# A change to a kernel

A Trainium2 kernel in Tile. Each change is traced through the code before it is run; then its result is given, and at the end why.

## The inputs

The reference program's inputs, by name, type and shape:

~~~text
x: float32 [64, 256, 256]
adj: float32 [64, 256, 256]
L0_gnn_theta: float32 [256, 256]
L0_gnn_W_h: float32 [256, 256]
L0_gnn_W_t: float32 [256, 256]
L0_gnn_b_t: float32 [256]
L0_ffn_W_ih: float32 [1024, 256]
L0_ffn_W_hh: float32 [1024, 256]
L0_ffn_b_ih: float32 [1024]
L0_ffn_b_hh: float32 [1024]
L0_ffn_W_lin: float32 [2, 256]
L0_ffn_b_lin: float32 [2]
L0_ffn_fw_att: float32 [1, 256]
L0_ffn_bw_att: float32 [1, 256]
L1_gnn_W: float32 [256, 256]
L1_gnn_b: float32 [256]
L1_ffn_Wt: float32 [1024, 256]
L1_ffn_bt: float32 [1024]
L1_ffn_sl_cvx: float32 [1024, 8]
L1_ffn_of_cvx: float32 [1024, 8]
L1_ffn_sl_ccv: float32 [1024, 8]
L1_ffn_of_ccv: float32 [1024, 8]
L1_ffn_alpha: float32 [1024]
L1_ffn_Wc: float32 [256, 1024]
L1_ffn_bc: float32 [1024]
L1_ffn_Wg: float32 [256, 1024]
L1_ffn_bg: float32 [1024]
L1_ffn_Wd: float32 [1024, 256]
L1_ffn_bd: float32 [256]
~~~

## The kernel

This version passes the check below. Parts that the changes do not touch are left out, as marked.

~~~python
import math
from contextlib import ExitStack
import concourse.bass as bass
import concourse.tile as tile
from concourse import mybir
from concourse.masks import make_identity
from concourse._compat import with_exitstack
F32 = mybir.dt.float32
F32R = mybir.dt.float32r
BF16 = mybir.dt.bfloat16
I16 = mybir.dt.int16
I32 = mybir.dt.int32
# ... lines 13 to 16 left out
PSUM = bass.MemoryType.PSUM
DRAM = bass.MemoryType.DRAM
P = 128
# ... lines 20 to 30 left out
RANKS = [rank for rank, count in RANK_COUNTS for _ in range(count)]
# ... lines 32 to 34 left out
HINGES = HRANKS[0]
BIG = 1e30
TINY = 1e-12
class Plan:
    class Op:
        def __init__(self, engine, cost, run, needs, at, takes, gives, moved):
# ... lines 41 to 43 left out
            self.ready, self.after, self.behind = 0.0, [], []
            for op in needs:
                op.after.append(self)
    def __init__(self, bufs, far, landing):
        self.bufs, self.far, self.landing = bufs, far, landing
        self.ops, self.last = [], {}
    def add(self, engine, cost, run, needs=(), at=0.0, takes=(), gives=(), moved=0.0, line=None):
        op = self.Op(engine, cost, run, needs, at, takes, gives, moved)
        if line is not None:
            if line in self.last:
                self.last[line].behind.append(op)
# ... lines 55 to 57 left out
        self.ops.append(op)
        return op
    def in_order(self):
        held, slots, until, freed = {}, {}, {}, {}
# ... lines 62 to 64 left out
        waiting = {op.engine: [] for op in self.ops}
        free = dict.fromkeys(waiting, 0.0)
        for op in self.ops:
            if op.left == 0:
                waiting[op.engine].append(op)
# ... lines 70 to 79 left out
        for _ in range(len(self.ops)):
            best = None
            for ops in waiting.values():
                for op in ops:
                    start = start_of(op)
                    if start is not None:
                        key = (start, op.at, op.nth)
                        if best is None or key < best[0]:
                            best = key, op
            (start, _, _), op = best
# ... lines 90 to 94 left out
            for key in op.takes:
                slots[key[0]].append(key)
# ... lines 97 to 104 left out
            for then in op.after + op.behind:
                then.left -= 1
                if then.left == 0:
                    waiting[then.engine].append(then)
            yield op
@with_exitstack
def kernel_body(ctx: ExitStack, tc: tile.TileContext, a: dict, out: bass.AP):
    nc = tc.nc
    B, N, D = a["x"].shape
    H = D
    K = D // P
    NC = N // P
    FF = a["Wt"].shape[0]
    NF = FF // P
    NP = a["sl_cvx"].shape[1]
    NG = 4 * H // P
    assert K == 2 and NC == 2
    const = ctx.enter_context(tc.tile_pool(name="const", bufs=1))
    dram = ctx.enter_context(tc.tile_pool(name="dram", bufs=1, space=DRAM))
    ident = const.tile([P, P], F32, name="ident")
    make_identity(nc, ident)
    ident_b = const.tile([P, P], BF16, name="ident_b")
    nc.vector.tensor_copy(ident_b, ident)
# ... lines 128 to 131 left out
    ones = const.tile([P, N], F32, name="ones")
# ... lines 133 to 135 left out
    BPB = min(8, B)
    NBLK = B // BPB
    TOK = BPB * N
    NT = B * NC
# ... lines 140 to 143 left out
    dis = const.tile([P, NT], F32, name="dis")
    NPR = 4 + 3 * HINGES
    odd = const.tile([P, NF], F32, name="odd")
    prm = const.tile([P, NF, NPR], F32, name="prm")
    num_f = const.tile([P, P], F32, name="num_f")
    with tc.tile_pool(name="num", bufs=1) as pool:
# ... lines 150 to 162 left out
    x1_d = dram.tile([B, N, D], F32, name="x1_d")
# ... lines 164 to 167 left out
    wT_d = dram.tile([D, FF], F32, name="wT_d")
    x2_d = dram.tile([B, N, D], F32, name="x2_d")
    tot_d = dram.tile([B, D], F32, name="tot_d")
    def token_rows(t):
        return t.rearrange("(c p) d -> p c d", p=P)
    def pay_rows(b, of=pay_d):
        blk, n0 = divmod(b * N, NB * P)
        return token_rows(of[blk][n0 : n0 + N, :])
# ... lines 176 to 194 left out
    def transposed(psum, x, b):
        pt = psum.tile([P, 2, 2 * P], F32, name=f"pt_{b}", tag="pt")
        for i in range(2):
            for j in range(2):
                nc.tensor.transpose(
                    pt[:, j, i * P : (i + 1) * P], x[:, i, j * P : (j + 1) * P], ident
                )
        return pt
    ew_d = dram.tile([P, NF, D + 1], BF16, name="ew_d")
    ewT_d = dram.tile([P, K, FF], BF16, name="ewT_d")
    unit_d = dram.tile([FF, 4 * D + NPR], F32, name="unit_d")
    wc_d = dram.tile([D, FF], F32, name="wc_d")
    wg_d = dram.tile([D, FF], F32, name="wg_d")
    wd_d = dram.tile([FF, D], F32, name="wd_d")
    keep_ctx = ExitStack()
    kp = keep_ctx.enter_context(tc.tile_pool(name="kp", bufs=1))
    w_max = kp.tile([P, NF], F32, name="w_max")
    w_min = kp.tile([P, NF], F32, name="w_min")
    def room_of(pool, ranks):
        bins = ranks[0] + 1
        room = pool.tile([P, bins], F32, name=f"room_{bins}")
        for i, n in enumerate(range(bins - 1, -1, -1)):
            nc.gpsimd.memset(room[:, i : i + 1], float(sum(r > n for r in ranks) * P))
        return room
    def sort(sp, psum, need, room, over, tag):
# ... lines 220 to 236 left out
        for j in cols:
            pt = psum.tile([P, 512], F32, name=f"pt_{tag}_{j.start}", tag="pc")
            pt = pt[:, : j.stop - j.start]
            nc.tensor.matmul(pt, ones_b, hot_c[:, j], start=True, stop=True)
            nc.vector.tensor_copy(tot_c[:, j], pt)
# ... lines 242 to 248 left out
        for j in cols:
            pt = psum.tile([P, 512], F32, name=f"pw_{tag}_{j.start}", tag="pc")
            pt = pt[:, : j.stop - j.start]
            nc.tensor.matmul(pt, earlier, hot_c[:, j], start=True, stop=True)
            nc.vector.tensor_tensor(pos_c[:, j], pos_c[:, j], pt, ALU.add)
        nc.vector.tensor_tensor(pos, pos, hot, ALU.mult)
        at = sp.tile([P, nb], F32, name=f"at_{tag}", tag="at")
# ... lines 256 to 264 left out
        pp = psum.tile([P, 2, nb], F32, name=f"pp_{tag}", tag="pc")
        ch = min(nb, 16)
        for i0 in range(0, nb, ch):
            some = slice(i0, i0 + ch)
            rhot = sp.tile([P, ch, P], BF16, name=f"rhot_{tag}_{i0}", tag=f"rhot{i0 // ch % 2}")
            nc.vector.tensor_tensor(
                rhot,
                row[:, some].unsqueeze(2).to_broadcast([P, ch, P]),
# ... lines 273 to 275 left out
            thot = sp.tile([P, ch, 2, nb], BF16, name=f"thot_{tag}_{i0}", tag=f"thot{i0 // ch % 2}")
            nc.vector.tensor_tensor(
                thot[:, :, 0, :],
                til[:, some].unsqueeze(2).to_broadcast([P, ch, nb]),
# ... lines 280 to 282 left out
            nc.vector.tensor_tensor(
                thot[:, :, 1, :],
                thot[:, :, 0, :],
                num_f[:, some].unsqueeze(2).to_broadcast([P, ch, nb]),
# ... lines 287 to 305 left out
    with tc.tile_pool(name="b0", bufs=1) as wp, tc.tile_pool(name="psb", bufs=1, space=PSUM) as psb:
        bias = wp.tile([6, 4 * P], F32, name="bias")
        part = wp.tile([6, 4 * P], F32, name="part")
        cols = wp.tile([P, 2, NG], F32, name="cols")
        for i, n in enumerate(("b_ih", "b_hh")):
# ... lines 311 to 315 left out
        for g in range(4):
            nc.tensor.transpose(
                pb[:, g * P : (g + 1) * P],
                thrice[:, 2 * g : 2 * g + 2, :].rearrange("p j i -> p (j i)"),
                ident,
# ... lines 321 to 327 left out
        def thirds(rows_b, b, part, nth):
            for i in range(3):
                nc.vector.tensor_copy(rows_b, b)
                if i < 2:
                    nc.vector.tensor_tensor(part, b, rows_b, ALU.subtract)
                    later = wp.tile([nth.shape[0], 1], F32, name=f"later_{i}", tag=f"later{nth.shape[0]}")
                    nc.vector.tensor_scalar(later, nth, float(i), None, ALU.is_gt)
                    nc.vector.tensor_tensor(part, part, b, ALU.subtract)
                    nc.vector.tensor_scalar(part, part, later, None, ALU.mult)
                    nc.vector.tensor_tensor(b, b, part, ALU.add)
        thirds(bias6, bias, part, nth)
        nc.vector.tensor_scalar(halves, num_f[:6, :], float(B), None, ALU.is_ge)
        nc.vector.tensor_scalar(halves, halves, second, None, ALU.is_equal)
        b_t = wp.tile([3, D], F32, name="b_t")
        nc.scalar.dma_start(b_t, a["b_t"][0].partition_broadcast(3))
        thirds(b_t3, b_t, part[:3, :D], rows[:3, 0:1])
        b_d = wp.tile([3, D], F32, name="b_d")
        nc.scalar.dma_start(b_d, a["bd"].partition_broadcast(3))
        thirds(b_d3[:, 0, :], b_d, part[:3, :D], rows[:3, 0:1])
# ... lines 347 to 352 stand in the diff
        tc.tile_pool(name="p1", bufs=2) as p1,
        tc.tile_pool(name="l1", bufs=4) as l1,
        tc.tile_pool(name="a1", bufs=3) as a1,
        tc.tile_pool(name="e1", bufs=1) as e1,
        tc.tile_pool(name="u1", bufs=2) as u1,
        tc.tile_pool(name="s1", bufs=4) as s1,
        tc.tile_pool(name="ps_t1", bufs=2, space=PSUM) as ps_t,
        tc.tile_pool(name="ps_f1", bufs=1, space=PSUM) as ps_f,
        tc.tile_pool(name="ps_m1", bufs=1, space=PSUM) as ps_m,
        tc.tile_pool(name="ps_a1", bufs=1, space=PSUM) as ps_a,
        tc.tile_pool(name="ps_d1", bufs=1, space=PSUM) as ps_d,
    ):
        w_thh = wp.tile([P, K, 2 * D], F32, name="w_thh")
# ... lines 366 to 369 left out
        class Batch0:
            def __init__(self, b):
                self.b = b
            def load(self):
                b = self.b
                self.x = l1.tile([P, NC, D], F32, name=f"x_{b}", tag="x")
                self.adjT = a1.tile([P, NC, N], F32, name=f"adjT_{b}", tag="adjT")
                nc.sync.dma_start(self.x, token_rows(a["x"][b]))
                nc.sync.dma_start(self.adjT, token_rows(a["adjT"][b]))
            def enter(self):
                b = self.b
                self.absT = p1.tile([P, NC, N], F32, name=f"absT_{b}", tag="absT")
                nc.scalar.activation(self.absT, self.adjT, AF.Abs)
                self.mom = moments(s1, self.x, b)
            def turn(self):
# ... lines 385 to 399 left out
                pt = transposed(ps_t, xn, b)
                self.xnT = p1.tile([P, K, N], F32, name=f"xnT_{b}", tag="xnT")
                nc.vector.tensor_copy(self.xnT, pt)
            def weigh(self):
                b = self.b
                def product(t, w, row=None):
                    for c in range(NC):
                        if row is not None:
                            nc.tensor.matmul(t[:, c, :], ones_b[:3, :], row, start=True, stop=False)
                        for k in range(K):
                            nc.tensor.matmul(
# ... lines 411 to 413 left out
                                start=(k == 0 and row is None),
# ... lines 415 to 425 left out
                nc.scalar.copy(self.het, pf[:, :, D:])
                pg = ps_m.tile([P, NC, D], F32, name=f"pg_{b}", tag="pg")
                product(pg, w_t, b_t3)
                self.th = e1.tile([P, NC, D], F32, name=f"th_{b}", tag="th")
                nc.scalar.activation(self.th, pg, AF.Tanh, scale=0.5)
            def spread(self):
# ... lines 432 to 447 left out
                nc.scalar.copy(rowsum[:, b * NC : (b + 1) * NC], pa[:, :, D])
                nc.vector.tensor_tensor(o, o, self.het, ALU.subtract)
                nc.vector.scalar_tensor_tensor(o, self.th, 1.0, o, ALU.add, ALU.mult)
# ... lines 451 to 456 left out
            def add(self):
                b = self.b
                x1 = self.x1 = p1.tile([P, NC, D], F32, name=f"x1_{b}", tag="x1")
                nc.vector.scalar_tensor_tensor(x1, self.e, -1.0, self.o, ALU.add, ALU.add)
                nc.sync.dma_start(token_rows(x1_d[b]), x1)
                self.mom = moments(s1, x1, f"1_{b}", "1")
            def leave(self):
                b = self.b
                xn = normalised(p1, self.x1, *self.mom, f"1_{b}")
                pt = transposed(ps_t, xn, f"1_{b}")
                nc.scalar.copy(XT[:, :, :, b], pt)
# ... lines 468 to 471 left out
        def unit_rows(f, j):
            return unit_d[f * P : (f + 1) * P, j * D : (j + 1) * D]
        def unit_tile(f):
# ... lines 475 to 478 left out
            for j, n in ((1, "Wc"), (2, "Wg")):
                w_k = u1.tile([P, K, P], F32, name=f"{n}_{f}", tag="w_k")
                nc.sync.dma_start(
                    w_k, a[n].rearrange("(k p) f -> p k f", p=P)[:, :, f * P : (f + 1) * P]
                )
                pt = ps_t.tile([P, K, P], F32, name=f"p{n}_{f}", tag="pt")
                for k in range(K):
                    nc.tensor.transpose(pt[:, k, :], w_k[:, k, :], ident)
                w_k = u1.tile([P, K, P], F32, name=f"{n}T_{f}", tag="w_k")
                nc.vector.tensor_copy(w_k, pt)
                nc.sync.dma_start(unit_rows(f, j), w_k.rearrange("p k f -> p (k f)"))
            top = u1.tile([P, 1], F32, name=f"w_top_{f}", tag="w_top")
            nc.vector.tensor_reduce(w_max[:, f : f + 1], w_f, AX.X, ALU.max)
            nc.vector.tensor_reduce(w_min[:, f : f + 1], w_f, AX.X, ALU.min)
            nc.vector.tensor_scalar(top, w_max[:, f : f + 1], -BETA, SHIFT, ALU.mult, ALU.add)
            ew_f = u1.tile([P, D + 1], BF16, name=f"ew_f{f}", tag="ew_f")
            nc.gpsimd.memset(ew_f[:, D : D + 1], 1.0)
            nc.scalar.activation(ew_f[:, :D], w_f, AF.Exp, scale=BETA, bias=top)
            nc.sync.dma_start(ew_d[:, f, :], ew_f)
            pe = ps_t.tile([P, K, P], BF16, name=f"pew_{f}", tag="pt")
            for k in range(K):
                nc.tensor.transpose(pe[:, k, :], ew_f[:, k * P : (k + 1) * P], ident_b)
            ewT_f = u1.tile([P, K, P], BF16, name=f"ewT_f{f}", tag="ewT_f")
            nc.vector.tensor_copy(ewT_f, pe)
# ... lines 503 to 508 stand in the diff
                if 0 <= i - late < B:
                    getattr(batches[i - late], piece)()
    TS = 4
    with (
        tc.tile_pool(name="w2", bufs=1) as wp,
        tc.tile_pool(name="p2", bufs=3) as p2,
        tc.tile_pool(name="y2", bufs=2) as y2,
        tc.tile_pool(name="q2", bufs=1) as q2,
        tc.tile_pool(name="q3", bufs=3) as q3,
        tc.tile_pool(name="e2", bufs=1) as ep,
        tc.tile_pool(name="ps_e2", bufs=1, space=PSUM) as ps_e,
        tc.tile_pool(name="ps_g2", bufs=1, space=PSUM) as ps_g,
        tc.tile_pool(name="ps_h2", bufs=1, space=PSUM) as ps_h,
# ... lines 522 to 536 stand in the diff
        w_lin = wp.tile([P, 2, P], F32, name="w_lin")
        lin_d = dram.tile([2, K, P], F32, name="lin_d")
        for i in range(2):
            nc.sync.dma_start(lin_d[i], a["W_lin"][:, :, i].rearrange("p k -> k p"))
        for j in range(2):
            for i in range(2):
                nc.sync.dma_start(w_lin[j * B : (j + 1) * B, i, :], lin_d[i, j].partition_broadcast(B))
        w_more = w_lin[:, 1, :]
        nc.vector.tensor_tensor(w_more, w_more, w_lin[:, 0, :], ALU.subtract)
        twin = wp.tile([P, P], F32, name="twin")
        for j in range(2):
            nc.vector.tensor_tensor(twin[:, j * B : (j + 1) * B], ident[:, :B], ident[:, B:], ALU.add)
        fw = wp.tile([P, P], F32, name="fw")
        bw = wp.tile([P, P], F32, name="bw")
        for n, t in (("fw", fw), ("bw", bw)):
            row_d = dram.tile([K, P], F32, name=f"{n}_d")
            nc.sync.dma_start(row_d, a[n].rearrange("p k -> k p"))
            for j in range(2):
                nc.sync.dma_start(t[j * B : (j + 1) * B, :], row_d[j].partition_broadcast(B))
        def gates_of(w, k, j):
            return w[:, k, :].rearrange("p (g j u) -> p j g u", g=4, j=2)[:, j]
        IFO, G, IF, O = (slice(*i) for i in ((0, 3), (3, 4), (0, 2), (2, 3)))
        bank_ifo, bank_g = (
            [ps_g.tile([P, 4, P], F32, name=f"{n}_{i}") for i in range(2)] for n in ("gates_ifo", "gates_g")
        )
        b_all = wp.tile([P, 4, P], F32, name="b_all")
        def bank(t, which):
            if which is G:
                return bank_g[t % 2][:, 0:1, :]
            return bank_ifo[t % 2][:, which, :]
        def add_to_gates(t, by, w, k, which):
            to = bank(t, which)
            for j in range(2):
                nc.tensor.matmul(
                    to[j * B : (j + 1) * B],
                    by,
                    gates_of(w, k, j)[:, which],
                    start=False,
                    stop=False,
                    tile_position=(0, j * B),
                    skip_group_check=True,
                )
        def project(t, *pieces):
            for k, which in pieces:
                add_to_gates(t, XT[:, k, t, :], w_ih, k, which)
        def steps(t, j):
            return slice(t, t + TS), slice(j * P, (j + 1) * P)
        def x1_steps(t):
            x1 = q3.tile([P, TS, P], F32, name=f"x1s_{t}", tag="x1s")
            for j in range(2):
                nt, du = steps(t, j)
                nc.sync.dma_start(x1[j * B : (j + 1) * B, :, :], x1_d[:, nt, du])
            return x1
        def over_steps(t):
            return t.unsqueeze(1).to_broadcast([P, TS, P])
        def summed(t, h, more):
            nonlocal sums
            x1 = x1_of.pop(0)
            if t + 2 * TS < N:
                x1_of.append(x1_steps(t + 2 * TS))
            yield
            pl = ps_l.tile([P, TS], F32, name=f"pl_{t}", tag="pl")
            nc.tensor.matmul(pl, twin, more, start=True, stop=True)
            was, sums = sums, y2.tile([P, TS + 1, P], F32, name=f"sums_{t}", tag="sums")
            if was is None:
                nc.vector.memset(sums[:, 0, :], 0.0)
# ... lines 603 to 609 stand in the diff
            def add_step(i):
                nc.vector.scalar_tensor_tensor(
                    pre[:, i + 1, :], h[:, i, :], g[:, i : i + 1], pre[:, i, :], ALU.mult, ALU.add
                )
            add_step(0)
            add_step(1)
# ... lines 616 to 621 stand in the diff
            nc.vector.tensor_tensor(x1, x1, w, ALU.add)
            yield
            w = q2.tile([P, TS, P], F32, name=f"wb_{t}", tag="w")
            nc.vector.tensor_tensor(w, pre[:, 1:, :], over_steps(bw), ALU.mult)
            yield
            nc.vector.tensor_tensor(x1, x1, w, ALU.subtract)
            for j in range(2):
                nt, du = steps(t, j)
                nc.sync.dma_start(x2_d[:, nt, du], x1[j * B : (j + 1) * B, :, :])
        for t in range(2):
            nc.tensor.matmul(bank(t, IF), halves, bias6[:, : 2 * P], start=True, stop=True)
            nc.tensor.matmul(
                bank(t, O), halves, bias6[:, 3 * P :], start=False, stop=True, skip_group_check=True
            )
            nc.tensor.matmul(bank(t, G), halves, bias6[:, 2 * P : 3 * P], start=True, stop=True)
# ... lines 637 to 707 stand in the diff
        nc.vector.tensor_scalar(rowsum, rowsum, 1.0, None, ALU.add)
        nc.vector.tensor_scalar(dis, rowsum, 0.0, None, ALU.is_equal)
# ... lines 710 to 716 stand in the diff
        cols = {}
        for n in ("bt", "alpha", "bc", "bg"):
            cols[n] = small(f"e_{n}", NF)
            nc.sync.dma_start(cols[n], a[n])
        z_lo, z_hi = small("z_lo", NF), small("z_hi", NF)
        for z, w, x in ((z_lo, w_min, LARGEST[0]), (z_hi, w_max, LARGEST[1])):
            V.tensor_tensor(z, w, cols["bt"], ALU.add)
            V.tensor_scalar(z, z, x, None, ALU.add)
        share = small("share", 2, NF)
        nc.scalar.activation(share[:, 0, :], cols["alpha"], AF.Sigmoid)
        V.tensor_scalar(share[:, 1, :], share[:, 0, :], -1.0, None, ALU.add)
        is_h, at_h, w_h = (small(n, NF, 2, NP) for n in ("is_h", "at_h", "w_h"))
        early = small("early", NP, NP)
# ... lines 730 to 733 left out
        HF = NF // 2
# ... lines 735 to 742 left out
        def envelope(kind, n, fs):
            def pair(name):
                return ep.tile(four, F32, name=f"{name}_{n}_{fs.start}", tag=name)
            def line(name):
                return ep.tile(wide, F32, name=f"{name}_{n}_{fs.start}", tag=name)
            def unit(name):
                return ep.tile([P, HF], F32, name=f"{name}_{n}_{fs.start}", tag=name)
# ... lines 750 to 819 left out
        prm_u = small("prm_u", NF, NPR)
# ... lines 821 to 823 left out
        for kind, n in enumerate(("cvx", "ccv")):
            for half in range(2):
                envelope(kind, n, slice(half * HF, (half + 1) * HF))
        one = small("one", NF)
# ... lines 828 to 831 left out
        num = [small(f"num_{i}", NF, NH) for i in range(2)]
        cur = is_h
        for i, step in enumerate((1, 2, 4, 8)):
# ... lines 835 to 840 left out
        order = sort(ep, ps_e, cur[:, :, NH - 1], room_of(ep, HRANKS), one[:, 0:1], "u")
        V.tensor_tensor(odd[:, 0:1], odd[:, 0:1], one[:, 0:1], ALU.add)
        order_i = ep.tile([P, NF], I32, name="order_i")
        V.tensor_copy(order_i, order)
        V.tensor_tensor(cur, cur, is_h, ALU.mult)
        sel, tmp = small("sel", NF, NH), small("tmp_h", NF, NH)
        for k in range(HINGES):
            sc, of, sg = (prm_u[:, :, 4 + 3 * k + n] for n in range(3))
            V.tensor_scalar(sel, cur, float(k + 1), None, ALU.is_equal)
            V.tensor_tensor(tmp, sel, w_h, ALU.mult)
            V.tensor_reduce(sc, tmp, AX.X, ALU.add)
            V.tensor_tensor(tmp, sel, at_h, ALU.mult)
            V.tensor_reduce(of, tmp, AX.X, ALU.add)
            V.tensor_scalar(sg, sc, 0.0, None, ALU.is_ge)
            V.tensor_scalar(sg, sg, 2.0, -1.0, ALU.mult, ALU.add)
            V.tensor_tensor(sc, sc, sg, ALU.mult)
            V.tensor_tensor(of, cols["bt"], of, ALU.subtract)
            V.tensor_tensor(of, of, sc, ALU.mult)
# ... lines 859 to 881 stand in the diff
        tc.tile_pool(name="w3", bufs=1) as wp,
        ExitStack() as ctx3,
    ):
        w_g = wp.tile([P, K, D], F32, name="w_g")
        b_g = wp.tile([P, D], F32, name="b_g")
        ew = wp.tile([P, NF, D + 1], BF16, name="ew")
        ewT = wp.tile([P, K, FF], BF16, name="ewT")
        nc.sync.dma_start(ew, ew_d)
        nc.sync.dma_start(ewT, ewT_d)
        nc.sync.dma_start(w_g, a["W"].rearrange("(k p) e -> p k e", p=P))
        nc.sync.dma_start(b_g, a["b"].partition_broadcast(P))
        bufs3 = {
            "x2": 6, "adjT": 6, "tot": 4, "xnT": 3, "hs": 3, "xn": 4, "xc": 4, "ex": 3, "exT": 3, "rT": 3, "xm": 3,
            "pt": 2, "mm": 2, "pc": 4,
        }
        pools3 = {
            n: ctx3.enter_context(
                tc.tile_pool(name=f"{n}3", bufs=k, **({"space": PSUM} if n in ("pt", "mm", "pc") else {}))
# ... lines 900 to 902 left out
        p3 = ctx3.enter_context(tc.tile_pool(name="p3", bufs=10))
# ... lines 904 to 906 left out
        def new3(key, shape, dtype=F32):
            name = "_".join(str(i) for i in key)
            made[key] = pools3[key[0]].tile(shape, dtype, name=f"l3_{name}", tag=key[0])
            return made[key]
        def pieces(b):
            dis_b = dis[:, b * NC : (b + 1) * NC]
# ... lines 913 to 916 left out
            def few(n, *shape):
                small[n] = p3.tile([P, *shape], F32, name=f"{n}_{b}", tag=n)
# ... lines 919 to 939 left out
            def offset():
# ... lines 941 to 962 left out
            def diagonal():
                for c in range(NC):
                    diag = got("adjT")[:, c, c * P : (c + 1) * P]
                    nc.gpsimd.tensor_tensor(diag, diag, ident, ALU.add)
            def turn():
                pt, xn = new3(("pt", b), [P, K, N]), made["xn", b, 1]
                for c in range(NC):
                    for k in range(K):
                        nc.tensor.transpose(pt[:, k, c * P : (c + 1) * P], xn[:, c, k * P : (k + 1) * P], ident)
            def keep():
                nc.scalar.copy(new3(("xnT", b), [P, K, N]), got("pt"))
            def by_weight():
                ph = new3(("mm", b, 1), [P, NC, D])
                for c in range(NC):
                    for k in range(K):
                        nc.tensor.matmul(
                            ph[:, c, :],
# ... lines 980 to 1033 left out
            def turn_powers():
                pe = new3(("pc", b, "e"), [P, K, N], BF16)
# ... lines 1036 to 1040 left out
            def keep_powers():
                nc.scalar.copy(new3(("exT", b), [P, K, N], BF16), made["pc", b, "e"])
            def totals(f0):
                def run():
                    pz = new3(("pc", b, f0), [P, 2, N])
# ... lines 1046 to 1055 left out
            def inverse(f0):
                def run():
                    rT = new3(("rT", b), [P, NF, N], BF16) if f0 == 0 else got("rT")
                    nc.scalar.activation(
                        rT[:, f0 : f0 + 2, :].bitcast(I16),
                        made["pc", b, f0].bitcast(I32),
# ... lines 1062 to 1066 left out
            def shares(c):
                def run():
                    pu = new3(("pc", b, "u", c), [P, D + 1])
                    for f in range(NF):
                        nc.tensor.matmul(
                            pu,
# ... lines 1073 to 1075 left out
                            stop=(f == NF - 1),
                        )
                return run
            def choose(c):
                def run():
                    i, xc, pu = b * NC + c, got("xc"), made["pc", b, "u", c]
                    xm = new3(("xm", b), [P, NC, D]) if c == 0 else got("xm")
                    left = few(f"left{c}", 1)
                    nc.vector.scalar_tensor_tensor(
                        xm[:, c, :], pu[:, :D], EVEN, xc[:, c, :], ALU.mult, ALU.is_ge, accum_out=left
                    )
                    nc.vector.reciprocal(left, left)
                    nc.vector.scalar_tensor_tensor(
                        xm[:, c, :], xc[:, c, :], left, pu[:, :D], ALU.mult, ALU.is_gt,
                        accum_out=need[:, i : i + 1],
                    )
                return run
            def keep_sum(c):
                i = b * NC + c
                return lambda: nc.scalar.copy(zinv[:, i : i + 1], made["pc", b, "u", c][:, D : D + 1])
# ... lines 1096 to 1098 left out
            PE, DVE, ACT, POOL, SP = "PE", "DVE", "ACT", "POOL", "SP"
# ... lines 1100 to 1106 left out
            t = put(
                SP, 0.6, load("tot", [P, D], lambda: tot_d[b].partition_broadcast(P)), (), ["tot"], at=early, moved=0.4
            )
            adj = put(
                SP, 0.6, load("adjT", [P, NC, N], lambda: token_rows(a["adjT"][b])), (), ["adjT"], at=early, moved=0.7
            )
            x = put(DVE, 0.68, add_tot, [x, t], gives=["tot"])
            x = put(DVE, 0.85, spread(2), [x])
            x = put(POOL, 1.3, lambda: (scale(2)(), offset()), [x])
            n1 = put(ACT, 0.84, by_line, [x], [("xn", b, 1)])
            more = put(POOL, 1.27, add_b, [n1])
            adj = put(POOL, 0.9, diagonal, [adj])
            x = put(PE, 0.62, turn, [n1], ["pt"], [("xn", b, 1)])
            x = put(ACT, 0.56, keep, [x], ["xnT"], ["pt"])
            x = put(PE, 1.87, by_weight, [x], [("mm", b, 1)], ["xnT"])
            x = put(ACT, 0.78, weigh, [x], ["hs"], [("mm", b, 1)])
            x = put(PE, 1.87, by_adj, [x, adj], [("mm", b, 2)], ["hs", "adjT"])
            x2 = put(DVE, 0.82, enter, [x, more], gives=[("mm", b, 2)])
            x = put(DVE, 0.85, spread(3), [x2])
            x = put(POOL, 0.95, scale(3), [x])
            n2 = put(DVE, 0.72, normal(3, ("xn", b)), [x], ["xn"], ["x2"])
# ... lines 1128 to 1130 left out
            x = put(DVE, 0.65, tops, [n2])
            lim = put(POOL, 0.6, limits, [x])
            x = put(DVE, 0.58, bound, [lim], ["xc"])
            x = put(ACT, 1.84, powers, [x], ["ex"])
            powered = x
            x = put(PE, 0.5, turn_powers, [x], [("pc", b, "e")], ["ex"])
            ex = put(ACT, 0.54, keep_powers, [x], ["exT"], [("pc", b, "e")])
            done = []
            for f0 in range(0, NF, 2):
                x = put(PE, 0.48, totals(f0), [ex], [("pc", b, f0)], ["exT"])
                done.append(put(ACT, 0.5, inverse(f0), [x] + done[-1:], ["rT"] if f0 == 0 else [], [("pc", b, f0)]))
            picked = []
            for c in range(NC):
                x = put(PE, 0.98, shares(c), done, [("pc", b, "u", c)], ["rT"])
                picked.append(
                    put(
                        DVE, 1.1, choose(c), [x, powered] + picked, ["xm"] if c == 0 else [],
                        [("pc", b, "u", c), "xc"],
                    )
                )
                put(ACT, 0.2, keep_sum(c), [x], gives=[("pc", b, "u", c)])
            x = put(DVE, 0.7, mask, picked, gives=["xn"])
            put(SP, 0.6, store("xm", lambda: pay_rows(b)[:, :, D : 2 * D]), [x], gives=["xm"], moved=0.7)
        for b in range(B):
            pieces(b)
        ENG = mybir.EngineType
        with tc.manual_schedule(engines={ENG.PE, ENG.DVE, ENG.Activation, ENG.Pool, ENG.SP}):
# ... lines 1158 to 1160 left out
    CH = 512
    BPC = CH // N
    NCH = TOK // CH
    class FeedForward:
        def __init__(self, wp, units_sorted):
            self.w_c = wp.tile([P, K, FF], F32, name="w_c")
            self.w_gt = wp.tile([P, K, FF], F32, name="w_gt")
            self.w_d = wp.tile([P, NF, D], F32, name="w_d")
            wc, wg, wd = (wc_d, wg_d, wd_d) if units_sorted else (a["Wc"], a["Wg"], a["Wd"])
# ... lines 1170 to 1175 left out
            if units_sorted:
                col["bc"], col["bg"] = prm[:, :, 2], prm[:, :, 3]
                return
            for n in ("bt", "alpha", "bc", "bg"):
                col[n] = wp.tile([P, NF], F32, name=f"col_{n}")
                nc.scalar.dma_start(col[n], a[n])
            lines = self.lines = {}
            for n in ("sl_cvx", "of_cvx", "sl_ccv", "of_ccv"):
                lines[n] = wp.tile([P, NF, NP], F32, name=f"lines_{n}")
                nc.scalar.dma_start(lines[n], a[n].rearrange("(t p) j -> p t j", p=P))
            self.s_a = wp.tile([P, NF], F32, name="s_a")
            self.s_b = wp.tile([P, NF], F32, name="s_b")
            nc.scalar.activation(self.s_a, col["alpha"], AF.Sigmoid)
# ... lines 1189 to 1191 left out
        def classical(self, xr, tag):
            both = []
            for n, wgt, bias, func in (
                ("cl", self.w_c, self.col["bc"], AF.Gelu),
                ("gg", self.w_gt, self.col["bg"], AF.Sigmoid),
            ):
                res = self.cgp.tile([P, NF, CH], F32, name=f"{n}_{tag}", tag=n)
                for f in range(NF):
                    pc = self.ps_c.tile([P, CH], F32, name=f"pc_{n}_{tag}_{f}", tag="pc")
                    for k in range(K):
                        nc.tensor.matmul(
                            pc,
# ... lines 1204 to 1208 left out
                    nc.scalar.activation(res[:, f, :], pc, func, bias=bias[:, f : f + 1])
                both.append(res)
            return both
        def fused(self, f, t, cl, gg, out, tag):
            ends = []
            for n, op in (("cvx", ALU.max), ("ccv", ALU.min)):
                end = self.p4.tile([P, CH], F32, name=f"{n}_{tag}_{f}", tag=n)
                for j in range(NP):
                    u = end
                    if j:
                        u = self.u4.tile([P, CH], F32, name=f"u_{n}_{tag}_{f}_{j}", tag="u")
# ... lines 1220 to 1228 left out
                ends.append(end)
# ... lines 1230 to 1237 left out
        def down(self, fused, res, tag):
            po = self.ps_o.tile([P, NC, D], F32, name=f"po_{tag}", tag="po")
            for c in range(NC):
                nc.tensor.matmul(po[:, c, :], ones[0:1, :P], self.b_d, start=True, stop=False)
                for f in range(NF):
                    nc.tensor.matmul(
# ... lines 1244 to 1247 left out
                        stop=(f == NF - 1),
                    )
                nc.vector.tensor_tensor(res[c], res[c], po[:, c, :], ALU.add)
    with ExitStack() as ctx4:
        wp = ctx4.enter_context(tc.tile_pool(name="w4", bufs=1))
# ... lines 1253 to 1256 left out
        with (
            tc.tile_pool(name="s4", bufs=1) as sp,
            tc.tile_pool(name="ps_s4", bufs=2, space=PSUM) as ps_s,
# ... lines 1260 to 1270 left out
        nc.vector.tensor_scalar(minus, ident, -1.0, None, ALU.mult)
        bufs = {
            "pay": 5, "xr": 3, "tk": 12, "row": 14, "acc": 8, "cl": 4, "gg": 4, "u": 4, "fu": 12, "sum": 3,
            "pc": 2, "pa": 1, "pv": 2, "po": 1, "top": 1,
        }
        pools = {
            n: ctx4.enter_context(
                tc.tile_pool(name=f"{n}4", bufs=k, **({"space": PSUM} if n in ("pc", "pa", "pv", "po", "top") else {}))
# ... lines 1279 to 1282 left out
        def place(i, of):
            j = i % NB
            return bass.IndirectOffsetOnAxis(ap=perm[i // NB][:, of, j : j + 1], axis=0)
        GT = CH // P
        NGR = NT // GT
        mixed = [[] for _ in range(NGR)]
        for j in range(NT):
            least = min((m for m in mixed if len(m) < GT), key=lambda m: sum(RANKS[k] for k in m))
            least.append(j)
        UNITS = [f for pair in zip(range(NF), range(NF - 1, -1, -1)) for f in pair][:NF]
        AHEAD = 0.4
        PE, DVE, ACT, POOL = "PE", "DVE", "ACT", "POOL"
        plan = Plan(bufs, far=0.4, landing=3.5)
        tiles = {}
        def new(key, shape, dtype=F32):
            name = "_".join(map(str, key))
            tiles[key] = pools[key[0]].tile(shape, dtype, name=name, tag=key[0])
            return tiles[key]
        def fetch_pay(g, q, i):
            def run():
                pay = new(("pay", g, q), [P, 2, D])
                nc.gpsimd.indirect_dma_start(
# ... lines 1305 to 1307 left out
        def pick(g, q, r, step):
            def run():
                xm = tiles["pay", g, q][:, 1, :]
                if r == 0 and step == 0:
                    tk = pools["tk"]
                    tiles["val", g, q] = tk.tile([P, BINS], F32, name=f"val_{g}_{q}", tag="val")
                    tiles["num", g, q] = tk.tile([P, BINS], U32, name=f"num_{g}_{q}", tag="num")
# ... lines 1315 to 1322 left out
        def turn_x(g, q):
            def run():
                if q == 0:
                    new(("xr", g), [P, K, CH])
                pt = new(("pc", g, q), [P, K, P])
# ... lines 1328 to 1357 left out
        def classical(g, f, n):
            wgt = ff.w_c if n == "cl" else ff.w_gt
            def run():
                pc = new(("pc", g, n, f), [P, CH])
# ... lines 1362 to 1374 left out
                    tiles["pc", g, n, f],
# ... lines 1376 to 1397 left out
        def hinge(g, f, k):
            sc, of, _ = (prm[:, f, 4 + 3 * k + n : 5 + 3 * k + n] for n in range(3))
# ... lines 1400 to 1402 left out
        def add_hinge(g, f, k):
            def run():
                pv, sg = tiles["pv", g, f], prm[:, f, 6 + 3 * k : 7 + 3 * k]
                nc.vector.scalar_tensor_tensor(pv, tiles["u", g, f, k], sg, pv, ALU.mult, ALU.add)
            return run
        def gate(g, f):
# ... lines 1409 to 1411 left out
        def more(g, f):
# ... lines 1413 to 1447 left out
        for g in range(NGR):
            n_all = max(1, sum(RANKS[i] - 1 for i in mixed[g]))
            done, kept, ends = 0, [], []
            for q, i in enumerate(mixed[g]):
# ... lines 1452 to 1466 left out
                pc, xr = ("pc", g, q), ("xr", g)
# ... lines 1468 to 1491 left out
            for part in range(NF // 2):
                kinds = ("gg", "cl") if part % 2 else ("cl", "gg")
                for j, (n, f) in enumerate((n, f) for n in kinds for f in UNITS[2 * part : 2 * part + 2]):
                    at, pc = g + 0.7 + part / 4 + j / 16, ("pc", g, n, f)
# ... lines 1496 to 1526 left out
        ENG = mybir.EngineType
        with tc.manual_schedule(engines={ENG.PE, ENG.DVE, ENG.Activation, ENG.Pool}):
# ... lines 1529 to 1545 left out
    with tc.If(bad > 0):
        with (
            tc.tile_pool(name="w5", bufs=1) as wp,
            tc.tile_pool(name="acc5", bufs=1) as accp,
            tc.tile_pool(name="xb5", bufs=3) as xbp,
            tc.tile_pool(name="p5", bufs=2) as p4,
            tc.tile_pool(name="u5", bufs=3) as u4,
            tc.tile_pool(name="cg5", bufs=1) as cgp,
            tc.tile_pool(name="ps_c5", bufs=4, space=PSUM) as ps_c,
            tc.tile_pool(name="ps_o5", bufs=3, space=PSUM) as ps_o,
        ):
# ... lines 1557 to 1564 left out
            with tc.For_i(0, NBLK, 1) as blk:
                acc = [accp.tile([P, TOK], F32, name=f"accg{f}", tag=f"acc{f}") for f in range(NF)]
                for j in range(BPB):
# ... lines 1568 to 1571 left out
                    pt = ps_c.tile([P, K, N], F32, name=f"ptg_{j}", tag="pc")
# ... lines 1573 to 1670 left out
~~~

## The check

Each version is built for the chip and then run in the instruction-level simulator with its race detector on. The run must end, and the outputs must be finite and agree with the reference within bounds. A version can fail by a data race, a semaphore race, a deadlock, NaN or inf, wrong values, a read of memory that it has not written, or a refusal by the build. The simulator fills memory that was never written with NaN and refuses most reads of bytes that still belong to an earlier tile. Tile gives a tile its slot at its first write; tiles of one tag take their slots in the order in which the code first writes them, while other ready work may be reordered; a deadlock over slots is found when the kernel is built.

## Change 1, to the kernel above

~~~diff
--- before.py
+++ after.py
@@ -347,6 +347,13 @@
         nc.vector.tensor_copy(b_d3[:, 1, :], b_d3[:, 0, :])
     xt_ctx = ExitStack()
     xt_pool = xt_ctx.enter_context(tc.tile_pool(name="xt", bufs=1))
+    w_ih = xt_pool.tile([P, K, 4 * H], F32, name="w_ih")
+    def load_gates(w, n):
+        for j, gate in enumerate((0, 1, 3, 2)):
+            nc.sync.dma_start(
+                w[:, :, j * H : (j + 1) * H],
+                a[n].rearrange("(k p) g -> p k g", p=P)[:, :, gate * H : (gate + 1) * H],
+            )
     XT = xt_pool.tile([P, K, N, B], F32, name="XT")
     with (
         tc.tile_pool(name="w1", bufs=1) as wp,
@@ -503,6 +510,8 @@
             nc.sync.dma_start(ewT_d[:, :, f * P : (f + 1) * P], ewT_f)
         batches = [Batch0(b) for b in range(B)]
         for i in range(B + 4):
+            if i == B // 2:
+                load_gates(w_ih, "W_ihT")
             if 4 <= i < 4 + NF:
                 unit_tile(i - 4)
             for piece, late in order:
@@ -522,15 +531,8 @@
         tc.tile_pool(name="ps_l2", bufs=1, space=PSUM) as ps_l,
     ):
         assert 2 * B == P and H == D
-        w_ih = wp.tile([P, K, 4 * H], F32, name="w_ih")
         w_hh = wp.tile([P, K, 4 * H], F32, name="w_hh")
-        GATES = (0, 1, 3, 2)
-        for w, n in ((w_ih, "W_ihT"), (w_hh, "W_hhT")):
-            for i, gate in enumerate(GATES):
-                nc.sync.dma_start(
-                    w[:, :, i * H : (i + 1) * H],
-                    a[n].rearrange("(k p) g -> p k g", p=P)[:, :, gate * H : (gate + 1) * H],
-                )
+        load_gates(w_hh, "W_hhT")
         b_lin = wp.tile([P, 2], F32, name="b_lin")
         nc.sync.dma_start(b_lin, a["b_lin"].partition_broadcast(P))
         nc.vector.tensor_tensor(b_lin[:, 0:1], b_lin[:, 1:2], b_lin[:, 0:1], ALU.subtract)
@@ -603,7 +605,10 @@
             else:
                 nc.scalar.copy(sums[:, 0, :], was[:, TS, :])
             pre = sums
-            nc.vector.scalar_tensor_tensor(x1, h, 2.0, x1, ALU.mult, ALU.add)
+            def add_h():
+                nc.vector.scalar_tensor_tensor(x1, h, 2.0, x1, ALU.mult, ALU.add)
+            if t + TS < N:
+                add_h()
             yield
             g = y2.tile([P, TS], F32, name=f"g_{t}", tag="g")
             nc.vector.tensor_scalar(g, pl, b_lin[:, 0:1], 0.0, ALU.add, ALU.is_gt)
@@ -616,6 +621,9 @@
             yield
             add_step(2)
             add_step(3)
+            if t + TS == N:
+                yield
+                add_h()
             w = q2.tile([P, TS, P], F32, name=f"wf_{t}", tag="w")
             nc.vector.tensor_tensor(w, pre[:, :TS, :], over_steps(fw), ALU.mult)
             yield
@@ -637,71 +645,8 @@
         nc.scalar.copy(b_all[:, IFO, :], bank(0, IFO))
         nc.scalar.copy(b_all[:, G, :], bank(0, G))
         project(0, *((k, which) for k in range(K) for which in (IFO, G)))
-        c_prev = hT = h_buf = h_was = more_was = sums = None
-        parts = []
-        x1_of = [x1_steps(0), x1_steps(TS)]
-        ENG = mybir.EngineType
-        def gate_of(h, more, i):
-            junk = q2.tile([P, P], F32, name=f"junk_{t}_{i}", tag="junk")
-            nc.vector.scalar_tensor_tensor(
-                junk, h[:, i, :], 1.0, w_more, ALU.mult, ALU.mult, accum_out=more[:, i : i + 1]
-            )
-        with tc.manual_schedule(engines={ENG.PE, ENG.Activation, ENG.DVE}):
-            for t in range(N):
-                def recur(which):
-                    for k in range(K if t else 0):
-                        add_to_gates(t, hT[:, k, :], w_hh, k, which)
-                sg = p2.tile([P, 2, P], F32, name=f"sg_{t}", tag="sg")
-                gt = p2.tile([P, P], F32, name=f"gt_{t}", tag="gt")
-                so = p2.tile([P, P], F32, name=f"so_{t}", tag="so")
-                cc = p2.tile([P, P], F32, name=f"cc_{t}", tag="cc")
-                th = p2.tile([P, P], F32, name=f"th_{t}", tag="th")
-                recur(IF)
-                nc.scalar.activation(sg, bank(t, IF), AF.Sigmoid)
-                recur(G)
-                nc.scalar.activation(gt, bank(t, G)[:, 0, :], AF.Tanh)
-                if t + 1 < N:
-                    project(t + 1, (0, G))
-                recur(O)
-                nc.scalar.activation(so, bank(t, O)[:, 0, :], AF.Sigmoid)
-                if t + 1 < N:
-                    project(t + 1, (0, IFO), (1, IF))
-                if t == 0:
-                    nc.vector.tensor_tensor(cc, sg[:, 0, :], gt, ALU.mult)
-                else:
-                    nc.vector.tensor_tensor(cc, sg[:, 1, :], c_prev, ALU.mult)
-                    nc.vector.tensor_tensor(gt, sg[:, 0, :], gt, ALU.mult)
-                    nc.vector.tensor_tensor(cc, cc, gt, ALU.add)
-                nc.scalar.activation(th, cc, AF.Tanh)
-                if t > 0:
-                    gate_of(h_buf, more, (t - 1) % TS)
-                if t % TS == 0:
-                    h_was, more_was = h_buf, more if t else None
-                    h_buf = p2.tile([P, TS, P], F32, name=f"h_{t}", tag="h")
-                    more = y2.tile([P, TS], F32, name=f"more_{t}", tag="more")
-                    if t:
-                        parts.append(summed(t - TS, h_was, more_was))
-                h = h_buf[:, t % TS, :]
-                nc.vector.tensor_tensor(h, so, th, ALU.mult)
-                ph = ps_h.tile([P, K, B], F32, name=f"ph2_{t}", tag="ph2")
-                nc.tensor.transpose(ph.rearrange("p k b -> p (k b)"), h, ident)
-                if t + 1 < N:
-                    project(t + 1, (1, G), (1, O))
-                hT = p2.tile([P, K, B], F32, name=f"hT_{t}", tag="hT")
-                nc.vector.tensor_copy(hT, ph)
-                if t + 2 < N:
-                    nc.scalar.copy(bank(t, IFO), b_all[:, IFO, :])
-                    nc.scalar.copy(bank(t, G), b_all[:, G, :])
-                parts = [part for part in parts if next(part, part) is not part]
-                c_prev = cc
-            gate_of(h_buf, more, TS - 1)
-            parts.append(summed(N - TS, h_buf, more))
-            while parts:
-                parts = [part for part in parts if next(part, part) is not part]
-        total = wp.tile([P, P], F32, name="total")
-        nc.vector.tensor_tensor(total, sums[:, TS, :], bw, ALU.mult)
-        for j in range(2):
-            nc.sync.dma_start(tot_d[:, j * P : (j + 1) * P], total[j * B : (j + 1) * B, :])
+        behind = ExitStack()
+        behind.enter_context(tc.high_priority(offset=-2000))
         some = wp.tile([P, NT], F32, name="some")
         mhalves = wp.tile([P, NT], F32, name="mhalves")
         nc.gpsimd.memset(mhalves, -0.5)
@@ -710,7 +655,6 @@
         nc.vector.tensor_scalar(some, dis, -1.0, 1.0, ALU.mult, ALU.add)
         nc.vector.tensor_tensor(dis, dis, rowsum, ALU.add)
         nc.gpsimd.tensor_tensor(dis, dis, mhalves, ALU.pow)
-        nc.vector.tensor_tensor(dis, dis, some, ALU.mult)
         V = nc.vector
         def small(name, *shape):
             return ep.tile([P, *shape], F32, name=name)
@@ -859,23 +803,109 @@
         for k, n in enumerate(("bc", "bg")):
             V.tensor_copy(prm_u[:, :, 2 + k], cols[n])
         nc.sync.dma_start(unit_d.rearrange("(t p) e -> p t e", p=P)[:, :, 4 * D :], prm_u)
-        for f in range(NF):
-            rows_f = ep.tile([P, 4 * D + NPR], F32, name=f"rows_f{f}", tag="rows_f")
-            nc.gpsimd.indirect_dma_start(
-                rows_f, None, unit_d, bass.IndirectOffsetOnAxis(ap=order_i[:, f : f + 1], axis=0)
-            )
-            V.tensor_copy(prm[:, f, :], rows_f[:, 4 * D :])
-            nc.sync.dma_start(wd_d[f * P : (f + 1) * P, :], rows_f[:, 3 * D : 4 * D])
-            for j, t_d in enumerate((wT_d, wc_d, wg_d)):
-                pt = ps_e.tile([P, K, P], F32, name=f"pu_{f}_{j}", tag="pc")
-                for k in range(K):
-                    c0 = j * D + k * P
-                    nc.tensor.transpose(pt[:, k, :], rows_f[:, c0 : c0 + P], ident)
-                w_k = ep.tile([P, K, P], F32, name=f"w_k{f}_{j}", tag="d")
-                V.tensor_copy(w_k, pt)
-                nc.sync.dma_start(
-                    t_d.rearrange("(k p) f -> p k f", p=P)[:, :, f * P : (f + 1) * P], w_k
+        behind.close()
+        def over_the_steps():
+            for _ in range(16):
+                yield
+            nc.vector.tensor_tensor(dis, dis, some, ALU.mult)
+            for _ in range(48):
+                yield
+            for f in range(NF):
+                rows_f = ep.tile([P, 4 * D + NPR], F32, name=f"rows_f{f}", tag="rows_f")
+                nc.gpsimd.indirect_dma_start(
+                    rows_f, None, unit_d, bass.IndirectOffsetOnAxis(ap=order_i[:, f : f + 1], axis=0)
                 )
+                for _ in range(4):
+                    yield
+                V.tensor_copy(prm[:, f, :], rows_f[:, 4 * D :])
+                nc.sync.dma_start(wd_d[f * P : (f + 1) * P, :], rows_f[:, 3 * D : 4 * D])
+                yield
+                for j, t_d in enumerate((wT_d, wc_d, wg_d)):
+                    pt = ps_e.tile([P, K, P], F32, name=f"pu_{f}_{j}", tag="pu")
+                    for k in range(K):
+                        c0 = j * D + k * P
+                        nc.tensor.transpose(pt[:, k, :], rows_f[:, c0 : c0 + P], ident)
+                        yield
+                    w_k = ep.tile([P, K, P], F32, name=f"w_k{f}_{j}", tag="w_k")
+                    V.tensor_copy(w_k, pt)
+                    nc.sync.dma_start(
+                        t_d.rearrange("(k p) f -> p k f", p=P)[:, :, f * P : (f + 1) * P], w_k
+                    )
+                    yield
+        c_prev = hT = h_buf = h_was = more_was = sums = None
+        parts, aside = [], over_the_steps()
+        x1_of = [x1_steps(0), x1_steps(TS)]
+        ENG = mybir.EngineType
+        def gate_of(h, more, i):
+            junk = q2.tile([P, P], F32, name=f"junk_{t}_{i}", tag="junk")
+            nc.vector.scalar_tensor_tensor(
+                junk, h[:, i, :], 1.0, w_more, ALU.mult, ALU.mult, accum_out=more[:, i : i + 1]
+            )
+        with tc.manual_schedule(engines={ENG.PE, ENG.Activation, ENG.DVE}):
+            for t in range(N):
+                def recur(which):
+                    for k in range(K if t else 0):
+                        add_to_gates(t, hT[:, k, :], w_hh, k, which)
+                sg = p2.tile([P, 2, P], F32, name=f"sg_{t}", tag="sg")
+                gt = p2.tile([P, P], F32, name=f"gt_{t}", tag="gt")
+                so = p2.tile([P, P], F32, name=f"so_{t}", tag="so")
+                cc = p2.tile([P, P], F32, name=f"cc_{t}", tag="cc")
+                th = p2.tile([P, P], F32, name=f"th_{t}", tag="th")
+                recur(IF)
+                nc.scalar.activation(sg, bank(t, IF), AF.Sigmoid)
+                recur(G)
+                nc.scalar.activation(gt, bank(t, G)[:, 0, :], AF.Tanh)
+                if t + 1 < N:
+                    project(t + 1, (0, G))
+                recur(O)
+                nc.scalar.activation(so, bank(t, O)[:, 0, :], AF.Sigmoid)
+                if t + 1 < N:
+                    project(t + 1, (0, IFO), (1, IF))
+                if t == 0:
+                    nc.vector.tensor_tensor(cc, sg[:, 0, :], gt, ALU.mult)
+                else:
+                    nc.vector.tensor_tensor(cc, sg[:, 1, :], c_prev, ALU.mult)
+                    nc.vector.tensor_tensor(gt, sg[:, 0, :], gt, ALU.mult)
+                    nc.vector.tensor_tensor(cc, cc, gt, ALU.add)
+                nc.scalar.activation(th, cc, AF.Tanh)
+                if t > 0:
+                    gate_of(h_buf, more, (t - 1) % TS)
+                if t % TS == 0:
+                    h_was, more_was = h_buf, more if t else None
+                    h_buf = p2.tile([P, TS, P], F32, name=f"h_{t}", tag="h")
+                    more = y2.tile([P, TS], F32, name=f"more_{t}", tag="more")
+                    if t:
+                        parts.append(summed(t - TS, h_was, more_was))
+                h = h_buf[:, t % TS, :]
+                nc.vector.tensor_tensor(h, so, th, ALU.mult)
+                next(aside, None)
+                ph = ps_h.tile([P, K, B], F32, name=f"ph2_{t}", tag="ph2")
+                nc.tensor.transpose(ph.rearrange("p k b -> p (k b)"), h, ident)
+                if t + 1 < N:
+                    project(t + 1, (1, G), (1, O))
+                hT = p2.tile([P, K, B], F32, name=f"hT_{t}", tag="hT")
+                nc.vector.tensor_copy(hT, ph)
+                if t + 2 < N:
+                    nc.scalar.copy(bank(t, IFO), b_all[:, IFO, :])
+                    nc.scalar.copy(bank(t, G), b_all[:, G, :])
+                parts = [part for part in parts if next(part, part) is not part]
+                c_prev = cc
+            for _ in aside:
+                pass
+            gate_of(h_buf, more, TS - 1)
+            final = summed(N - TS, h_buf, more)
+            next(final)
+            next(final)
+            parts = [part for part in parts if next(part, part) is not part]
+            next(final)
+            next(final)
+            total = wp.tile([P, P], F32, name="total")
+            nc.vector.tensor_tensor(total, sums[:, TS, :], bw, ALU.mult)
+            for j in range(2):
+                nc.sync.dma_start(tot_d[:, j * P : (j + 1) * P], total[j * B : (j + 1) * B, :])
+            for part in (*parts, final):
+                for _ in part:
+                    pass
     xt_ctx.close()
     keep_ctx.close()
     with (
~~~

### Trace

1. Hunks in order.
 - Hunk 1: `w_ih` becomes a tile of `xt_pool` (tag w_ih, beside `XT`), and `load_gates` is defined.
 - Hunk 2: `load_gates(w_ih, "W_ihT")` runs at `i == B // 2` of the phase 1 loop.
 - Hunk 3: the old two-weight load is removed and `load_gates(w_hh, "W_hhT")` kept.
 - Hunks 4 and 5: in `summed`, the write of `x1` by `h` moves behind one extra yield for the last group.
 - Hunk 6: the recurrence leaves its place, and `high_priority(offset=-2000)` opens.
 - Hunk 7: `dis * some` leaves its place.
 - Hunk 8: the gather of unit rows becomes the generator `over_the_steps`, with PSUM tag "pu" and SBUF tag "w_k". The recurrence follows and advances it. The tail is rewritten with `final`.

2. `w_ih` bytes. `2 * B == P` gives B = 64, and the load is issued at i = 32 of 68. The four copies take j = 0..3 from gates (0, 1, 3, 2), as the removed loop did, so columns 0..1023 are all filled before `project(0, ...)`. The tile lives until `xt_ctx.close()`, which stands after the recurrence. Each operand is [P, 2, 256] on both sides. `w_hh` is filled by the same helper.

3. Does the move overflow SBUF? The tile is 2·1024·4 = 8192 bytes per partition. Phase 2 held it already; its growth is at most one `w_k` of 1024 bytes. Phase 1 grows by 8 KiB beside `XT`, which has 2·256·64·4 = 131072 bytes. Many tiles of phase 1 and const stand in lines left out, so no total can be formed. This remains an open risk, not a finding.

4. PSUM in phase 2. Each gate tile [P, 4, P] F32 is 2048 bytes, one bank; two ifo and two g make 4. "ph2" is one, "pl" one, "pc" in `ps_e` one, and "pu" adds one. The sum is exactly 8, the number of banks the Trainium skill states. Every printed PSUM tile in `sort` carries tag "pc"; other uses in the envelope's omitted lines are not shown. On the printed lines it fits with none to spare.

5. Do the transposes into "pu" disturb the gate accumulation, which uses `start=False`? The Trainium skill's PSUM page says a first_mm write clears bits only in its own 2 KiB bank and written quadrants. "pu" occupies its own bank, so the bits of the four gate banks stay. The two halves k = 0 and k = 1 are disjoint columns and neither accumulates. A recurrence step between them touches other banks.

6. Generator by hand. Calls at t = 0..15 pass the first 16 yields, and t = 16 emits `dis * some`. Its inputs come from `nc.gpsimd.tensor_tensor(dis, dis, mhalves, ALU.pow)` and from the DVE write of `some`, both earlier in the code; Tile tracks that edge. The next 48 yields make t = 64 the first gather. Each f takes 4 + 1 + 3·3 = 14 yields: f = 0 gathers at t = 64, copies `prm` at 68, transposes its first half at 69, its second at 70, and copies to `w_k` at 71. f = 1 gathers at t = 78. Whatever remains after t = 255 is emitted by `for _ in aside: pass`, so no unit is lost.

7. Could one buffer of `rows_f`, "pu" or `w_k` deadlock? The gather for f = 1 needs the transposes and the `wd_d` store of f = 0, all emitted before it. The second `pt` needs the copy out of the first, emitted one call before. The second `w_k` needs the store of the first, likewise earlier. Each of these waits points backwards in code, as do those from the manually ordered PE and DVE streams to the envelope, `order` and `order_i`. The separate "pu" tag also stops the interleaved transposes from sharing a slot queue with `sort`'s "pc". No cycle follows.

8. DRAM order: `unit_d` receives `prm_u` by a DMA on sync and is then read by the Pool gather. Queue order would not suffice, since the Trainium skill's DMA page requires the first DMA's completion; the dependency on `unit_d` is visible in the access (`unit_d` is the gather's source), and Tile generates the wait. `order_i` is likewise a named operand of the gather.

9. Names across the move. `w_more`, `twin`, `fw` and `bw` are set before the envelope. In the printed lines the envelope rebinds `w`, `x`, `z`, `cols`, `order` and `sg`, among others; the recurrence rewrites `sg` before use, while `load_gates` takes `w` as a parameter. `sums` is initialised before `summed` first executes. `gate_of` reads `t`, which is 255 after the loop: junk_255_2 in the loop and junk_255_3 after it differ.

10. Tail, the place where an order could break. `summed(248)` is appended at t = 252 and advanced at the ends of 252, 253, 254 and 255: first yield, then `sums_248`, then add_step 0 and 1, then add_step 2 and 3 with wf. After the loop, `final` takes next 1 (pops the last `x1`) and next 2 (reads `was[:, TS, :]` of `sums_248`). That slice was written by `add_step(3)` at t = 255, before the read.
 Next 3 does add_step 0 and 1. Next 4 does 2 and 3 and stops at the new `if t + TS == N: yield`. Hence `sums[:, TS, :]` exists when `total` reads it.

11. Is the shared "w" slot taken out of order? One advance of `parts` does `x1 += wf_248`. The closing loop finishes part 248 first (wb_248, subtract, store), then `final` runs `add_h`, wf_252 and wb_252. Its `add_h` still precedes both updates and the store, so each sum is unchanged apart from none being skipped. `x1s` is popped once per group: 0, 4, ..., 252, the same 64 tiles.
 `sums` with two buffers: `sums_252` replaces `sums_244`, whose part ended at t = 254.

12. `dis`: moving the multiply places it before phase 3, its next printed reader (`dis_b`). `total` and `tot_d` are written before the phase 3 loads. The removed blocks carried no explicit waits.

13. What `manual_schedule` does with negative-priority work on the same engines is not shown; since the dependencies between that work and the recurrence run backwards in code, either program order or gap filling satisfies them.

14. Weighing: no certain fault was found. The riskiest new access is `final`'s read of `was[:, TS, :]` and the `total` read, closed by `add_step(3)` before each. What remains is space: a PSUM count at exactly 8 banks and 8 KiB more in phase 1, either of which would show as a build refusal. The forecast is a pass.

Verdict before the run: it passes the check (chance of passing: 77 in 100).

### Result

The version passed the check. It also gave the right result on a Trainium2 chip.

## Why change 1 passed

A near version deadlocked:

~~~text
DeadlockException: Deadlock detected!
Tile wf_252_19572 (needed by I-19573, InstTensorTensor from kernel.py::628) is waiting for a slot of tag 'w' of pool 'q2' (bufs=1); all of that tag's slots are held by wb_248_19569.
If the tiles on a line above must be live at the same time, raise bufs= for their tag or give some of them another tag.
  line 1697, in kernel: with tile.TileContext(nc) as tc:
~~~

From that version to this one:

~~~diff
--- before.py
+++ after.py
@@ -647,5 +647,5 @@
         project(0, *((k, which) for k in range(K) for which in (IFO, G)))
         behind = ExitStack()
-        behind.enter_context(tc.high_priority(offset=-(10**6)))
+        behind.enter_context(tc.high_priority(offset=-2000))
         some = wp.tile([P, NT], F32, name="some")
         mhalves = wp.tile([P, NT], F32, name="mhalves")
@@ -822,10 +822,10 @@
                 yield
                 for j, t_d in enumerate((wT_d, wc_d, wg_d)):
-                    pt = ps_e.tile([P, K, P], F32, name=f"pu_{f}_{j}", tag="pc")
+                    pt = ps_e.tile([P, K, P], F32, name=f"pu_{f}_{j}", tag="pu")
                     for k in range(K):
                         c0 = j * D + k * P
                         nc.tensor.transpose(pt[:, k, :], rows_f[:, c0 : c0 + P], ident)
                         yield
-                    w_k = ep.tile([P, K, P], F32, name=f"w_k{f}_{j}", tag="d")
+                    w_k = ep.tile([P, K, P], F32, name=f"w_k{f}_{j}", tag="w_k")
                     V.tensor_copy(w_k, pt)
                     nc.sync.dma_start(
@@ -904,7 +904,7 @@
             for j in range(2):
                 nc.sync.dma_start(tot_d[:, j * P : (j + 1) * P], total[j * B : (j + 1) * B, :])
-            parts.append(final)
-            while parts:
-                parts = [part for part in parts if next(part, part) is not part]
+            for part in (*parts, final):
+                for _ in part:
+                    pass
     xt_ctx.close()
     keep_ctx.close()
~~~

The riskiest place is tag 'w' of pool `q2`, which has one buffer. `summed` fills it twice, as `wf_` and as `wb_`, and reads each only after a `yield`.

When the closing loop starts, part 248 has had five advances, four in the loop over `t` and one after it. The fifth emitted `x1 += wf_248`. Its sixth writes `wb_248`, and its seventh emits the subtract that reads it. `final` has had four and stands at the `yield` under `if t + TS == N:`; its fifth runs `add_h()` and writes `wf_252`.

The near version's `while parts:` alternates the two. After `wb_248` comes `wf_252`, and only then the subtract. The slot is freed by that subtract, which stands behind the waiting write in DVE's program order under `manual_schedule`. The message names this pair: `wf_252` waits and `wb_248` holds.

Here `for part in (*parts, final):` with its inner `for _ in part:` drains part 248, subtract included, before `wf_252`.

The kernel before the change also used `while parts:`, but its last group started there from its first piece, so part 248 ended on that loop's third round (its seventh advance in all), before `wf_252` on the fourth.

The rule, that a held slot must be freed by work not queued behind the waiter, comes from the message and the code. The near version's tag and offset edits are not named in the message and were not run apart.

The trace in hindsight. Step 11 decided it: it asked whether the 'w' slot is taken out of order and answered that the closing loop "finishes part 248 first (wb_248, subtract, store)". Recounted, this holds: five advances done, two left, and `wf_252` only afterwards. It did not say that alternating the parts would deadlock, and step 14 named the reads of `was[:, TS, :]` and `total` as riskiest instead.

The counts of 14 yields per unit, 8192 bytes, 8 banks and gathers at t = 64 and 78 hold.

Steps 3 and 4 rested on left-out lines; the build settles that SBUF and PSUM have room. Step 13 left the negative priority with `manual_schedule` open; the run shows that this version's offset builds and runs.

To carry over. When generators that share a one-buffer tag are advanced in turn under a manual schedule, write out the tail's order advance by advance and check that the last read of the held tile is emitted before the next tile of that tag is first written.
